# Patch embedding, selective state-space layer and capacity-limited expert feed-forward on tokens

A Trainium2 kernel in raw Bass, and a series of changes to it. Each change is traced through the code, then its result is given.

The kernel takes 64 images as 32 pairs and runs one software-pipelined `body` per pair on each engine, with explicit semaphores that only count upward. A pair's state-space layer is cut into 12 units: TensorE spreads B into `ps_b` (`spread_b`), VectorE forms `bx` in a ring of six `hb` buffers and scans it with decays made by ScalarE, GpSimd multiplies by C (`times_c`), and TensorE sums the states (`state_sum`). The same bodies prepare the next pair's projections and finish the previous pair's output, normalisation and router product. After the last pair the arena is reused for routing under a capacity, and tiles of 256 slots go through the expert layers with a ring of four weight buffers.

## The inputs

The reference program's inputs, by name, type and shape:

~~~text
x: float32 [64, 3, 224, 224]
cls_tok: float32 [1, 1, 192]
L0_tok_W: float32 [192, 768]
L0_tok_b: float32 [192]
L0_attn_W_in: float32 [192, 768]
L0_attn_conv_w: float32 [4, 384, 384]
L0_attn_conv_b: float32 [384]
L0_attn_W_x: float32 [384, 32]
L0_attn_W_dt: float32 [384, 384]
L0_attn_b_dt: float32 [384]
L0_attn_A_log: float32 [384, 16]
L0_attn_D: float32 [384]
L0_attn_W_out: float32 [384, 192]
L0_attn_gamma: float32 [192]
L0_attn_beta: float32 [192]
L0_ffn_switch_w: float32 [192, 8]
L0_ffn_switch_b: float32 [8]
L0_ffn_w1: float32 [8, 192, 768]
L0_ffn_b1: float32 [8, 768]
L0_ffn_w2: float32 [8, 768, 192]
L0_ffn_b2: float32 [8, 192]
~~~

## The kernel

This version passes the check below. Parts that the changes do not touch are left out, as marked.

~~~python
from contextlib import ExitStack
import concourse.bass as bass
from concourse import mybir
F32 = mybir.dt.float32
I32 = mybir.dt.int32
BF16 = mybir.dt.bfloat16
U32 = mybir.dt.uint32
ALU = mybir.AluOpType
ACT = mybir.ActivationFunctionType
AX = mybir.AxisListType
ds = bass.ds
P = 128
IMAGES = 64
PAIRS = IMAGES // 2
PATCHES = 196
L = PATCHES + 1
TOK = IMAGES * L
N2 = 2 * L
H0 = 99
HSTEP = L - H0
DIM = 192
DLO = DIM - P
PD = 768
KP = PD // P
INNER = 384
MB = INNER // P
NS = 16
LEAD = 3
TAPS = 4
E = 8
FF = 768
KF = FF // P
CAP = int(1.25 * TOK / E)
COLS = 2 * IMAGES
TS = 256
TILES = TOK // TS + E
SLOTS = TILES * TS
GRING = 4
FULL = TILES // GRING * GRING
SC = SLOTS // P
NOBODY = 1 << 15
BISECT = 29
EPS = 1e-5
SP = 4
NG = NS // SP
NQ = P // 32
UNITS = MB * NG
BUFS = 6
LAG = 3
REP = 16 * SP
DDU = 16 * MB * NQ
PIECES = (0, 2, 3)
POOL0 = 5
POOL_SET = 8 + 2 * GRING
ARENA = 43800
W_HI = FF + FF // 2
W_DOWN = KF * DIM
def need(eng, sem, count):
    if not isinstance(count, int) or count > 0:
        eng.wait_ge(sem, count)
def build(nc, x, cls_tok, tok_w, tok_b, w_inx, w_zlo, w_zhi, conv_w, conv_b, w_x, w_dt, b_dt, a_log, d_skip, w_out, gamma,
          beta, sw_w, sw_b, w_pack, b2, out):
    rows_dram = nc.dram_tensor("rows_scratch", (TOK, 2 * DIM), F32, kind="Internal").ap()
    slot_dram = nc.dram_tensor("slot_scratch", (SLOTS, 1), I32, kind="Internal").ap()
    gate_dram = nc.dram_tensor("gate_scratch", (TOK, 2), F32, kind="Internal").ap()
    ddu_dram = nc.dram_tensor("delta_du_scratch", (2, MB, 32, 2, NQ, N2), F32, kind="Internal").ap()
    with ExitStack() as ctx:
        def sb(name, shape, dt=F32):
            return ctx.enter_context(nc.sbuf_tensor(name, shape, dt))
        def sem(name):
            return ctx.enter_context(nc.semaphore(name))
# ... lines 72 to 77 left out
        wx = sb("wx", [P, MB, 4, 2 * NS])
        pick = sb("pick", [P, 2 * NG, P], BF16)
        gather_q = sb("gather_q", [P, 32])
        skip = sb("skip", [P, MB, P])
# ... lines 82 to 97 left out
        def carve(parts, *shape):
            n = 1
            for k in shape:
                n *= k
            v = arena[0:parts, at[0]:at[0] + n]
            at[0] += n + n % 2
            if len(shape) == 2:
                v = v.rearrange("p (a b) -> p a b", a=shape[0])
            elif len(shape) == 3:
                v = v.rearrange("p (a b c) -> p a b c", a=shape[0], b=shape[1])
            elif len(shape) == 4:
                v = v.rearrange("p (a b c d) -> p a b c d", a=shape[0], b=shape[1], c=shape[2])
            return v
        patches = carve(P, KP, 2, L)
        h = [carve(H0, 4, DIM) for _ in range(2)]
# ... lines 113 to 115 left out
        t_hi = carve(P, 2, L + 3)
        xz = [carve(P, 2 * MB, N2) for _ in range(2)]
        spv = carve(P, MB, N2)
        spe = carve(P, MB, N2)
        ddu = carve(P, MB, 2, N2)
        delta, du = ddu[:, :, 0, :], ddu[:, :, 1, :]
        rep = [carve(P, 2, NQ, N2) for _ in range(MB)]
        bcf = carve(P, N2)
        c_rep = [carve(P, NG, N2) for _ in range(2)]
        bc3 = [carve(P, L).bitcast(BF16) for _ in range(2)]
        y = carve(P, MB, N2)
        hb_at = at[0]
        hb = [carve(P, NQ, N2) for _ in range(BUFS)]
        rows = [carve(H0, 4, 2 * DIM) for _ in range(2)]
        h2_lo = carve(P, 4, H0)
        h2_hi = carve(P, 4, H0)
        st1, st2, st3 = (carve(H0, 4, 6) for _ in range(3))
        mv1, mv2, mv3 = (carve(H0, 4, 2) for _ in range(3))
        rs1, rs2, rs3 = (carve(H0, 4) for _ in range(3))
        nb1, nb2, nb3 = (carve(H0, 4) for _ in range(3))
        raw_taps = arena[:, hb_at:hb_at + TAPS * MB * INNER].rearrange("p (t k n) -> p t k n", t=TAPS, k=MB)
        raw_win = y.rearrange("p a b -> p (a b)")[:, 0:MB * DIM].rearrange("p (k n) -> p k n", k=MB)
        a_end = at[0]
        at[0] = 0
        ex = carve(H0, COLS, E)
        oh = carve(H0, E, COLS)
        member = carve(H0, E, COLS)
        place = carve(H0, E, COLS)
        sel = carve(H0, E, COLS)
        tot = carve(H0, E, COLS)
# ... lines 146 to 184 left out
        banks = ctx.enter_context(nc.psum_tensor("banks", [P, 8 * 512], F32))
# ... lines 186 to 220 left out
        s_bc3 = sem("bc_parts_ready")
        s_bb = sem("b_spread")
        s_cb = sem("c_spread")
        s_spa = sem("softplus_abs")
        s_spe = sem("softplus_exp")
        s_spt = sem("softplus_rounded")
        s_spc = sem("softplus_rest")
        s_spl = sem("softplus_ln")
        s_spd = sem("softplus_sum")
        s_delta = sem("delta_ready")
        s_du = sem("du_ready")
        s_a = sem("decay_ready")
        s_bx = sem("bx_ready")
        s_scan = sem("scan_done")
        s_mulp = sem("hc_by_gpsimd_ready")
        s_cc = sem("c_copied")
        s_pow = [sem(f"deviation_ready{i}") for i in range(3)]
        s_var = [sem(f"variance_ready{i}") for i in range(3)]
        s_ddu = sem("delta_du_stored")
        s_rep = [sem(f"delta_du_spread{m}") for m in range(MB)]
        s_oev = sem("out_product_copied")
        s_dx = sem("skip_product_done")
        s_onorm = sem("out_normalised")
        s_ysum = sem("state_sum_done")
        s_yev = sem("y_ready")
        s_opmm = sem("out_product_done")
# ... lines 247 to 258 left out
        s_trb_copied = sem("back_transposes_copied")
        s_lgmm = sem("logits_product_done")
        s_lg = sem("logits_ready")
        s_d = sem("dve_step")
# ... lines 263 to 289 left out
        s_put = [sem(f"tile_rows_stored{i}") for i in range(2)]
        CLEAR = 5
        CONSTS = 20
        BC, DT, Z = MB, MB + 1, 2 * MB + 1
        OUT, BT, ROUTE = 3, 20, 22
        TOKS, FT, CS = (10, 11), (16, 17), (14, 15, 18, 19)
        K_OF = (0, 1, 2, 5, 6, 7, 8, 9, 12, 13)
        def kbank(k, odd):
            return ps_k2[(k + odd) % 2]
        def hidden_part(g, f):
            r = g % 2
            if f < 4:
                return ps_hid[r][f % 2][:, f // 2 * TS:(f // 2 + 1) * TS]
            return ps_last[f - 4][:, r * TS:(r + 1) * TS]
        block = ctx.enter_context(nc.Block())
        @block.sync
        def _(sp):
            for dst, src in (
                (wtok[:, :, :], tok_w), (wz_lo[:, :], w_zlo), (wz_hi[0:DLO, :], w_zhi), (wdt[:, :, :], w_dt),
# ... lines 309 to 319 left out
            def load_patches(n):
                need(sp, s_tokmm, 2 * n)
                sp.dma_start(patches[:, :, :, 1:L], x[ds(n, 1)].rearrange("o p k b n -> (o p) k b n")
                             if not isinstance(n, int) else x[n]).then_inc(s_patch, 16)
            def store_rows(n, r):
                sp.wait_ge(s_rows, n + 1)
                t = rows_dram[ds(n * N2, N2), :].rearrange("(b t) d -> t b d", b=2)
                v = rows[r].rearrange("p (b f) d -> p b f d", f=2)
                sp.dma_start(t[0:H0], v[:, :, 0, :]).then_inc(s_stored[r], 16)
                sp.dma_start(t[H0:L], v[1:H0, :, 1, :]).then_inc(s_stored[r], 16)
            def store_ddu(n, r):
                sp.wait_ge(s_du, n + 1)
                for m in range(MB):
                    for q in range(NQ):
                        sp.dma_start(ddu_dram[r, m, :, :, q, :], ddu[q * 32:(q + 1) * 32, m]).then_inc(s_ddu, 16)
                sp.wait_ge(s_ddu, DDU * (n + 1))
                sp.wait_ge(s_clsrow, 16)
            def load_rep(n, r, m):
                need(sp, s_scan, 2 * UNITS * (n - 1) + 2 * NG * (m + 1))
                for j in range(SP):
                    sp.dma_start(rep[m][j * 32:(j + 1) * 32], ddu_dram[r, m]).then_inc(s_rep[m], 16)
            def body(i, r, front, tok):
                if tok:
# ... lines 343 to 368 left out
            def load_expert(k, g):
                need(sp, s_m2, k - GRING + 1)
                need(sp, s_mbias, k - GRING + 1)
                e = sp.value_load(tile_ex[0:1, ds(k, 1)], min_val=0, max_val=E - 1)
                sp.dma_start(wp[g], w_pack[ds(e, 1)].rearrange("o p n -> (o p) n")).then_inc(s_w[g], 16)
                sp.dma_start(b2r[g], b2[ds(e, 1), :].rearrange("o n -> (o n)").partition_broadcast(P)).then_inc(s_w[g], 16)
# ... lines 375 to 377 left out
            def gates_out():
                sp.wait_ge(s_gate, 1)
                g = gate_dram.rearrange("(b t) w -> t b w", t=L)
                v = gates.rearrange("p (b f) w -> p b f w", f=2)
                sp.dma_start(g[0:H0], v[:, :, 0, :]).then_inc(s_gated, 16)
                sp.dma_start(g[H0:L], v[1:H0, :, 1, :]).then_inc(s_gated, 16)
# ... lines 384 to 394 left out
        def _(pool):
# ... lines 396 to 401 left out
            def rstd(n, which):
# ... lines 403 to 405 left out
                pool.wait_ge(s_mv, n + 1)
                pool.tensor_tensor(mv[:, :, 0], mv[:, :, 0], small[0:H0, 1, :], ALU.mult)
                pool.tensor_tensor(mv[:, :, 1], mv[:, :, 1], small[0:H0, 2, :], ALU.add).then_inc(s_var[which - 1], 1)
                pool.wait_ge(s_var[which - 1], n + 1)
                pool.tensor_tensor(rs[:, :], mv[:, :, 1], small[0:H0, 0, :], ALU.pow).then_inc(s_pow[which - 1], 1)
                pool.wait_ge(s_pow[which - 1], n + 1)
                pool.tensor_tensor(nb[:, :], mv[:, :, 0], rs[:, :], ALU.mult).then_inc(s_out, 1)
            def times_c(n, r, u):
                pool.wait_ge(s_scan, 2 * (UNITS * n + u + 1))
                pool.wait_ge(s_cc, NG * n + u % NG + 1)
                v = hb[u % BUFS]
                pool.tensor_tensor(v[:, :, :], v[:, :, :], c_rep[r][:, u % NG].unsqueeze(1).to_broadcast([P, NQ, N2]),
                                   ALU.mult).then_inc(s_mulp, 1)
            def rest_bc(n, r):
                pool.wait_ge(s_gev, 10 * n + BC + 1)
                pool.tensor_tensor(bcf, bcf, bc3[r], ALU.subtract).then_inc(s_bcrest, 1)
            def fill_rows(n, r):
                pool.wait_ge(s_h, 2 * (n + 1))
                need(pool, s_stored[r], 16 * (n - r))
                pool.tensor_tensor(rows[r][:, :, 0:DIM], h[r][:, :, :], bet[:, :].unsqueeze(1).to_broadcast([H0, 4, DIM]),
                                   ALU.add).then_inc(s_hbeta, 1)
            def apply_gamma(n):
                pool.wait_ge(s_onorm, n + 1)
                pool.tensor_tensor(ob[:, :, :], ob[:, :, :], gam[:, :].unsqueeze(1).to_broadcast([H0, 4, DIM]),
                                   ALU.mult).then_inc(s_gam, 1)
            def add_residual(n, r):
                pool.wait_ge(s_gam, n + 1)
                pool.wait_ge(s_hbeta, n + 1)
                pool.tensor_tensor(rows[r][:, :, 0:DIM], rows[r][:, :, 0:DIM], ob[:, :, :], ALU.add).then_inc(s_h2, 1)
            def softplus_rest(n):
                pool.wait_ge(s_spe, n + 1)
                pool.tensor_tensor(spv[:, :, :], spv[:, :, :], spe[:, :, :], ALU.add).then_inc(s_spd, 1)
                pool.wait_ge(s_spd, n + 1)
                pool.wait_ge(s_spt, n + 1)
                pool.tensor_tensor(spv[:, :, :], spv[:, :, :], delta[:, :, :], ALU.subtract).then_inc(s_spc, 1)
            def make_delta(n, r):
                pool.wait_ge(s_spl, n + 1)
                pool.wait_ge(s_spc, n + 1)
                pool.tensor_tensor(delta[:, :, :], spv[:, :, :], du[:, :, :], ALU.add).then_inc(s_delta, 1)
                pool.wait_ge(s_delta, n + 1)
                pool.tensor_tensor(du[:, :, :], delta[:, :, :], xz[r][:, 0:MB, :], ALU.mult).then_inc(s_du, 1)
            def body(i, r, front, tokens):
                back = not isinstance(i, int) or i >= 1
                o = 1 - r
                n = i + 1
                for u in range(UNITS):
# ... lines 452 to 456 left out
                        rstd(i + 2, 1)
                    if u:
                        times_c(i, r, u - 1)
                    elif back:
                        times_c(i - 1, o, UNITS - 1)
                    if u == 2:
                        fill_rows(i, r)
                    if front and u == 5:
                        rest_bc(n, o)
                    if front and u == 7:
                        make_delta(n, o)
                    if back and u == 8:
                        apply_gamma(i - 1)
                        add_residual(i - 1, o)
                    if back and u == 10:
                        rstd(i - 1, 3)
            pool.wait_ge(s_pool0, POOL0)
            rstd(0, 1)
            rstd(1, 1)
# ... lines 476 to 485 left out
            n = PAIRS - 1
            times_c(n, 1, UNITS - 1)
            rstd(n, 2)
            apply_gamma(n)
# ... lines 490 to 516 left out
            def scatter(u, r):
                pool.wait_ge(s_fill, 16)
                pool.wait_ge(s_dest[r], u)
                for c in range(8):
                    pool.indirect_dma_start(
                        out=slot_dram, out_offset=bass.IndirectOffsetOnAxis(ap=sidx[r][:, c:c + 1].bitcast(U32), axis=0),
                        in_=sval[r][:, c:c + 1], in_offset=None, bounds_check=last_slot, oob_is_err=False,
                    ).then_inc(s_scat[r], 16)
# ... lines 525 to 539 left out
            def put(g, u):
                r = g % 2
                pool.wait_ge(s_gated, 32)
                pool.wait_ge(s_mo[g], u)
                for f in range(2):
                    pool.indirect_dma_start(
                        out=out, out_offset=bass.IndirectOffsetOnAxis(ap=pidx[r][:, f:f + 1].bitcast(U32), axis=0),
                        in_=mo[r][:, f, :], in_offset=None, bounds_check=last_token, oob_is_err=False,
                    ).then_inc(s_put[r], 16)
# ... lines 549 to 559 left out
        def _(act):
            act.wait_ge(s_const, 16 * CONSTS)
            act.activation(neg_a[:, :], neg_a[:, :], ACT.Exp).then_inc(s_nega, 1)
            act.wait_ge(s_nega, 1)
            act.activation(neg_a[:, :], neg_a[:, :], ACT.Copy, scale=-1.0).then_inc(s_nega, 1)
            def decays(n, k):
                m, g = k // (2 * NG), k // 2 % NG
                if k % (2 * NG) == 0:
                    act.wait_ge(s_rep[m], REP * (n + 1))
                need(act, s_scan, 2 * UNITS * n + k - 1)
                for f in range(2):
                    q = k % 2 * 2 + f
                    c = (m * NG + g) * NQ + q
                    d = rep[m][:, 0, q, :].rearrange("p (b t) -> p b t", b=2)[:, :, 1:L]
                    o = decay[k % 2][:, f * N2:(f + 1) * N2].rearrange("p (b t) -> p b t", b=2)[:, :, 1:L]
                    ins = act.activation(o, d, ACT.Exp, scale=neg_a[:, c:c + 1])
                ins.then_inc(s_a, 1)
            def normalise(n, dst, src, rs, nb, s_rs, s_out, cs):
                if cs[0] == 0:
                    act.wait_ge(s_rs, n + 1)
                for c in cs:
                    ins = act.activation(dst(c), src(c), ACT.Identity, scale=rs[:, c:c + 1], bias=nb[:, c:c + 1])
                if cs[-1] == 3:
                    ins.then_inc(s_out, 1)
            def front_norm(n, r):
                need(act, s_trf, 2 * n)
                normalise(n, lambda c: hn[:, c, :], lambda c: h[r][:, c, :], rs1, nb1, s_rs1, s_hn, range(4))
            def copy_out(n, o, b):
                act.wait_ge(s_opmm, 2 * n + b + 1)
                if b == 0:
                    need(act, s_h2, n)
                act.activation(ob[:, 2 * b:2 * b + 2, :].rearrange("p f d -> p (f d)"), kbank(OUT + b, o)[0:H0, 0:2 * DIM],
                               ACT.Copy).then_inc(s_oev, 1)
            def out_norm(n, cs):
                normalise(n, lambda c: ob[:, c, :], lambda c: ob[:, c, :], rs2, nb2, s_rs2, s_onorm, cs)
            def row_norm(n, r):
                need(act, s_trb, 2 * (n - 1))
                normalise(n, lambda c: rows[r][:, c, DIM:2 * DIM], lambda c: rows[r][:, c, 0:DIM], rs3, nb3, s_rs3, s_rows,
                          range(4))
            def copy_front_t(n, o, b):
                act.wait_ge(s_trf, 2 * n + b + 1)
                if b == 0:
                    need(act, s_gmm, 10 * n)
                v = kbank(FT[b], o)
                act.activation(t_lo[:, b, 1:L + 1], v[:, 0:L], ACT.Copy)
                act.activation(t_hi[0:DLO, b, 1:L + 1], v[0:DLO, L:2 * L], ACT.Copy)
                act.activation(t_hi[DLO:P, b, 0:L], v[0:DLO, L:2 * L], ACT.Copy).then_inc(s_trf_copied, 1)
            def copy_c(n, r, g):
                act.wait_ge(s_cb, NG * n + g + 1)
                need(act, s_mulp, UNITS * (n - 1))
                act.activation(c_rep[r][:, g], kbank(CS[g], 1 - r)[:, 0:N2], ACT.Copy).then_inc(s_cc, 1)
            def copy_product(n, r, t):
                act.wait_ge(s_gmm, 10 * n + t + 1)
                src = kbank(K_OF[t], 1 - r)[:, 0:N2]
                if t < BC:
                    if t == 0:
                        need(act, s_dx, MB * (n - 1))
                        need(act, s_du, n - 1)
                    ins = act.activation(xz[r][:, t, :], src, ACT.Identity, bias=cb[:, t:t + 1])
                elif t == BC:
                    need(act, s_cb, NG * (n - 1))
                    need(act, s_bb, UNITS * (n - 1))
                    need(act, s_bc3, n)
                    act.activation(bcf, src, ACT.Copy)
                    ins = act.activation(bc3[r], src, ACT.Copy)
                elif t < Z:
                    m = t - DT
                    if m == 0:
                        need(act, s_delta, n)
                    act.activation(spv[:, m, :], src, ACT.Relu, bias=bdt[:, m:m + 1])
                    ins = act.activation(spe[:, m, :], src, ACT.Abs, bias=bdt[:, m:m + 1])
                else:
                    if t == Z:
                        need(act, s_yev, MB * (n - 1))
                    ins = act.activation(xz[r][:, MB + t - Z, :], src, ACT.Copy)
                ins.then_inc(s_gev, 1)
            def middle_bc(n, r):
                act.wait_ge(s_bcrest, n + 1)
                act.activation(bc3[r][DLO:P], bcf[DLO:P], ACT.Copy).then_inc(s_bcmid, 1)
            def silu_x(n, r):
                act.wait_ge(s_gev, 10 * n + BC)
                act.activation(xz[r][:, 0:MB, :], xz[r][:, 0:MB, :], ACT.Silu).then_inc(s_x, 1)
            def silu_z(n, r):
                act.wait_ge(s_gev, 10 * (n + 1))
                act.activation(xz[r][:, MB:2 * MB, :], xz[r][:, MB:2 * MB, :], ACT.Silu).then_inc(s_z, 1)
            def softplus_exp(n):
                act.wait_ge(s_gev, 10 * n + Z)
                act.activation(spe[:, :, :], spe[:, :, :], ACT.Exp, scale=-1.0).then_inc(s_spe, 1)
            def softplus_ln(n):
                act.wait_ge(s_spe, n + 1)
                need(act, s_ddu, DDU * n)
                act.activation(du[:, :, :], spe[:, :, :], ACT.Ln, bias=1.0).then_inc(s_spl, 1)
            def copy_back_t(n, o, b):
                act.wait_ge(s_trb, 2 * n + b + 1)
                if b == 0:
                    need(act, s_lgmm, n)
                v = kbank(BT + b, o)
                act.activation(h2_lo[:, 2 * b:2 * b + 2, :], v[:, 0:2 * H0], ACT.Copy)
                act.activation(h2_hi[0:DLO, 2 * b:2 * b + 2, :], v[0:DLO, 2 * H0:4 * H0], ACT.Copy).then_inc(s_trb_copied, 1)
            def body(i, r, front, tokens):
                back = not isinstance(i, int) or i >= 1
                o = 1 - r
                n = i + 1
                for k in range(2 * UNITS):
                    decays(i, k)
                    if front:
                        for t in {3: (0,), 5: (1,), 7: (2,), 10: (BC,), 11: (DT,), 12: (DT + 1,), 13: (DT + 2,),
                                  14: (Z,), 17: (Z + 1,), 18: (Z + 2,)}.get(k, ()):
                            copy_product(n, o, t)
                        if k == 7:
                            silu_x(n, o)
                    if k == 7:
                        silu_z(i, r)
                    if back and k in (8, 9):
                        copy_out(i - 1, r, k - 8)
# ... lines 675 to 702 left out
            for t in range(10):
# ... lines 704 to 708 left out
                if t == Z - 1:
                    softplus_exp(0)
                    softplus_ln(0)
            for g in range(NG):
                copy_c(0, 0, g)
            front_norm(1, 1)
# ... lines 715 to 719 left out
                body(i, 0, True, True)
                body(i + 1, 1, True, True)
            body(PAIRS - 2, 0, True, False)
            body(PAIRS - 1, 1, False, False)
            n = PAIRS - 1
            copy_out(n, 0, 0)
            copy_out(n, 0, 1)
            out_norm(n, range(4))
            row_norm(n, 1)
            copy_back_t(n, 0, 0)
            copy_back_t(n, 0, 1)
            act.wait_ge(s_exin, 1)
            act.activation(ex, ex, ACT.Exp).then_inc(s_exout, 1)
            def batch(t, r):
                need(act, s_scat[r], 16 * 8 * ((t - r) // 2) if isinstance(t, int) else 64 * (t - r))
                act.activation(sidx[r], desti[:, ds(t * 8, 8)], ACT.Copy)
                act.activation(sval[r], ids[:, ds(t * 8, 8)], ACT.Copy).then_inc(s_dest[r], 1)
            act.wait_ge(s_desti, 1)
            batch(0, 0)
# ... lines 739 to 742 left out
            def tile_copies(k, g):
                act.wait_ge(s_mtr, k + 1)
                need(act, s_m1, k - 1)
                act.activation(g_t[g % 2][:, 0, :], ps_t[:, 0:TS], ACT.Copy)
                act.activation(g_t[g % 2][0:DLO, 1, :], ps_t[0:DLO, TS:2 * TS], ACT.Copy)
                act.activation(g_t[g % 2][DLO:P, 1, :], ps_t[0:DLO, TS:2 * TS], ACT.Copy).then_inc(s_mtc, 1)
            def gelus(k, g):
                b1 = wp[g][:, W_HI + W_DOWN:]
                act.wait_ge(s_m1, k + 1)
                need(act, s_m2, k - 1)
                for f in range(KF):
                    act.activation(hid[g % 2][:, f, :], hidden_part(g, f), ACT.Gelu, bias=b1[:, f:f + 1]).then_inc(s_hid, 1)
            def turn(k, g, copies=True, hidden=True):
                if copies:
                    tile_copies(k + 2, (g + 2) % GRING)
                if hidden:
                    gelus(k + 1, (g + 1) % GRING)
# ... lines 760 to 770 left out
        def _(pe):
# ... lines 772 to 781 left out
            VPROD = n
# ... lines 783 to 791 left out
            def front_t(n, o, b):
                pe.wait_ge(s_hn, n + 1)
                v = kbank(FT[b], o)
                for f in (1, 0):
                    c = f * HSTEP
                    pe.transpose(v[:, c:c + H0], hn[:, 2 * b + f, 0:P], ident[0:H0, 0:H0])
                    mm = pe.transpose(v[0:DLO, L + c:L + c + H0], hn[:, 2 * b + f, P:DIM], ident[0:H0, 0:H0])
                mm.then_inc(s_trf, 1)
            def conv(n, r, t):
# ... lines 801 to 803 left out
                for k in range(TAPS):
                    pe.matmul(v[:, 0:N2], v_lo[:, k, c], t_lo[:, :, k:k + L], start=(k == 0), stop=False)
                for k in range(2):
                    mm = pe.matmul(v[:, 0:N2], v_hi[:, k, c], t_hi[:, :, 2 * k:2 * k + L], start=False, stop=(k == 1))
                mm.then_inc(s_gmm, 1)
            def bc(n, r):
                v = kbank(K_OF[BC], 1 - r)
                pe.wait_ge(s_x, n + 1)
                for k in range(MB):
                    mm = pe.matmul(v[:, 0:N2], wx[:, k].rearrange("p c n -> p (c n)"), xz[r][:, k, :], start=(k == 0),
                                   stop=(k == MB - 1))
                mm.then_inc(s_gmm, 1)
            def dt(n, r, t):
                v = kbank(K_OF[t], 1 - r)
                c = slice((t - DT) * P, (t - DT + 1) * P)
                for k in range(MB):
                    mm = pe.matmul(v[:, 0:N2], wdt[:, k, c], xz[r][:, k, :], start=(k == 0), stop=(k == MB - 1))
                mm.then_inc(s_gmm, 1)
            def z(n, r, t):
                v = kbank(K_OF[t], 1 - r)
                c = slice((t - Z) * P, (t - Z + 1) * P)
                pe.matmul(v[:, 0:N2], wz_lo[:, c], t_lo[:, :, 1:L + 1], start=True, stop=False)
                pe.matmul(v[:, 0:N2], wz_hi[:, c], t_hi[:, :, 1:L + 1], start=False, stop=True).then_inc(s_gmm, 1)
            def spread_b(n, r, u):
                if u == 0:
                    pe.wait_ge(s_bc3, n + 1)
                need(pe, s_bx, UNITS * n + u)
                pe.matmul(ps_b[:, 0:N2], pick[:, u % NG, :], bc3[r], start=True, stop=True).then_inc(s_bb, 1)
            def spread_c(n, r, g):
                pe.wait_ge(s_bc3, n + 1)
                pe.matmul(kbank(CS[g], 1 - r)[:, 0:N2], pick[:, NG + g, :], bc3[r], start=True, stop=True).then_inc(s_cb, 1)
            def state_sum(n, r, u):
                m, g = u // NG, u % NG
                if g == 0:
                    need(pe, s_yev, MB * n + m)
                    pe.wait_ge(s_x, n + 1)
                    pe.matmul(ps_y[:, 0:N2], skip[:, m, :], xz[r][:, m, :], start=True, stop=False,
                              skip_group_check=True).then_inc(s_dx, 1)
                pe.wait_ge(s_mulp, UNITS * n + u + 1)
                for q in range(NQ):
                    mm = pe.matmul(ps_y[q * 32:(q + 1) * 32, 0:N2], gather_q[:, :], hb[u % BUFS][:, q, :], start=False,
                                   stop=(g == NG - 1), skip_group_check=True)
                mm.then_inc(s_ysum, 1)
            def out_product(n, o, b):
                if b == 0:
# ... lines 849 to 856 left out
            def back_t(n, r, o, b):
                pe.wait_ge(s_rows, n + 1)
                v = kbank(BT + b, o)
                for f in range(2):
                    src = rows[r][:, 2 * b + f, DIM:2 * DIM]
                    pe.transpose(v[:, f * H0:(f + 1) * H0], src[:, 0:P], ident[0:H0, 0:H0])
                    mm = pe.transpose(v[0:DLO, (2 + f) * H0:(3 + f) * H0], src[:, P:DIM], ident[0:H0, 0:H0])
                mm.then_inc(s_trb, 1)
            def router(n, o):
                pe.wait_ge(s_trb_copied, 2 * (n + 1))
                for c in range(4):
                    v = kbank(ROUTE, o)[0:H0, c * E:(c + 1) * E]
                    pe.matmul(v, h2_lo[:, c, :], sww_lo[:, :], start=True, stop=False)
                    mm = pe.matmul(v, h2_hi[:, c, :], sww_hi[:, :], start=False, stop=True)
                mm.then_inc(s_lgmm, 1)
            def body(i, r, front, tokens):
                back = not isinstance(i, int) or i >= 1
                o = 1 - r
                n = i + 1
                for u in range(UNITS):
                    if u + 1 < UNITS:
                        spread_b(i, r, u + 1)
                    elif front:
                        spread_b(n, o, 0)
                    if u >= LAG:
                        state_sum(i, r, u - LAG)
                    elif back:
                        state_sum(i - 1, o, UNITS + u - LAG)
                    if front and u == 0:
                        need(pe, s_cc, NG * (i + 1))
                        need(pe, s_trb_copied, 2 * (i - 1))
                        conv(n, o, 0)
# ... lines 889 to 894 left out
                    if back and u == 3:
                        if front:
                            pe.wait_ge(s_gev, 10 * n + 2)
                        else:
                            pe.wait_ge(s_cc, NG * n)
                            pe.wait_ge(s_lg, i - 1)
                        out_product(i - 1, r, 0)
# ... lines 902 to 939 left out
                    if tokens and u == 10:
                        pe.wait_ge(s_cc, NG * n + 1)
                        front_t(i + 2, r, 0)
                        pe.wait_ge(s_cc, NG * n + 2)
                        front_t(i + 2, r, 1)
                    if front and u == 11:
                        if tokens:
                            pe.wait_ge(s_trf_copied, 2 * (i + 2) + 1)
                        else:
                            pe.wait_ge(s_cc, NG * n + 1)
                        spread_c(n, o, 2)
                        if tokens:
                            pe.wait_ge(s_trf_copied, 2 * (i + 3))
                        else:
                            pe.wait_ge(s_cc, NG * n + 2)
                        spread_c(n, o, 3)
                    if back and u == 11:
                        if front:
                            pe.wait_ge(s_cc, NG * n + 3)
                        else:
                            pe.wait_ge(s_oev, 2 * i)
                        back_t(i - 1, o, r, 0)
                        if front:
                            pe.wait_ge(s_cc, NG * n + 4)
                        back_t(i - 1, o, r, 1)
                        router(i - 1, r)
# ... lines 966 to 1020 left out
            def rank(src):
                for half in range(2):
                    v = src.rearrange("p e c -> p (e c)")[:, half * 512:(half + 1) * 512]
                    pe.matmul(ps_k[half][0:H0, :], before, v, start=True, stop=True)
                    mm = pe.matmul(ps_g[half][0:H0, :], every, v, start=True, stop=True)
                mm.then_inc(s_ranked, 1)
# ... lines 1027 to 1037 left out
            def tile_t(k, g):
                pe.wait_ge(s_gat[g], 64 * ((k - g) // GRING + 1) if isinstance(k, int) else 64 // GRING * (k - g) + 64)
                need(pe, s_mtc, k)
                for f in range(2):
                    pe.transpose(ps_t[:, f * P:(f + 1) * P], grow[g][:, f, DIM:DIM + P], ident[:, :])
                    mm = pe.transpose(ps_t[0:DLO, TS + f * P:TS + (f + 1) * P], grow[g][:, f, DIM + P:2 * DIM], ident[:, :])
                mm.then_inc(s_mtr, 1)
            def hidden(k, g):
                pe.wait_ge(s_w[g], 32 * ((k - g) // GRING + 1) if isinstance(k, int) else 32 // GRING * (k - g) + 32)
                pe.wait_ge(s_mtc, k + 1)
                need(pe, s_hid, KF * (k - 1))
# ... lines 1049 to 1071 left out
            def turn(k, g, nxt=True, after=True):
                if nxt:
                    hidden(k + 1, (g + 1) % GRING)
                if after:
                    tile_t(k + 2, (g + 2) % GRING)
                expert_out(k, g)
# ... lines 1078 to 1088 left out
        def _(dve):
# ... lines 1090 to 1112 left out
            for j in range(SP):
                v = slice(j * 32, (j + 1) * 32)
                if j in PIECES:
                    dve.tensor_copy(pick[v, :, :].rearrange("p g (j r) -> p (g j) r", j=SP),
                                    ident[v, v].unsqueeze(2).to_broadcast([32, 32, 32]))
                ins = dve.tensor_copy(gather_q[v, :], ident[v, v])
            for m in range(MB):
                ins = dve.tensor_scalar(skip[:, m, :], ident[:, :], dsk[:, m:m + 1], None, ALU.mult)
            ins.then_inc(s_dve0, 1)
            def embed(n, r, b):
                if b == 0:
                    need(dve, s_hbeta, n - 1)
                dve.wait_ge(s_tokmm, 2 * n + b + 1)
                dve.tensor_tensor(h[r][:, 2 * b:2 * b + 2, :], kbank(TOKS[b], r)[0:H0, 0:2 * DIM].rearrange(
                    "p (f d) -> p f d", f=2), tok_bias[:, :, :], ALU.add).then_inc(s_h, 1)
# ... lines 1128 to 1135 left out
                for c in range(4):
                    ins = dve.bn_aggr(mv[:, c, :], st[:, c, :])
                ins.then_inc(s_mv, 1)
            def front_stats(n, r):
                stats(n, lambda c: h[r][:, c, :], st1, mv1, s_h, 2 * (n + 1), s_rs1, s_st1, s_mv1)
            def bx(n, u):
                m = u // NG
                if u % NG == 0:
                    dve.wait_ge(s_rep[m], REP * (n + 1))
                dve.wait_ge(s_bb, UNITS * n + u + 1)
                need(dve, s_ysum, UNITS * n + u - BUFS + 1)
                dve.tensor_tensor(hb[u % BUFS][:, :, :], rep[m][:, 1],
                                  ps_b[:, 0:N2].unsqueeze(1).to_broadcast([P, NQ, N2]), ALU.mult).then_inc(s_bx, 1)
            def scan(n, k):
                dve.wait_ge(s_a, 2 * UNITS * n + k + 1)
                if k % 2 == 0:
                    dve.wait_ge(s_bx, UNITS * n + k // 2 + 1)
                v = hb[k // 2 % BUFS].rearrange("p q t -> p (q t)")[:, k % 2 * 2 * N2:(k % 2 + 1) * 2 * N2]
                dve.tensor_tensor_scan(v, decay[k % 2], v, 0.0, ALU.mult, ALU.add).then_inc(s_scan, 1)
            def last_bc(n, r):
                v = slice(P - 2 * NS, P)
                dve.wait_ge(s_bcmid, n + 1)
                dve.tensor_tensor(bc3[r][v], bcf[v], bc3[r][v], ALU.subtract).then_inc(s_bc3, 1)
            def take_y(n, r, m):
                dve.wait_ge(s_ysum, UNITS * n + NG * (m + 1))
                if m == 0:
                    dve.wait_ge(s_z, n + 1)
                    need(dve, s_opmm, 2 * n)
                dve.tensor_tensor(y[:, m, :], xz[r][:, MB + m, :], ps_y[:, 0:N2], ALU.mult).then_inc(s_yev, 1)
            def out_stats(n):
                stats(n, lambda c: ob[:, c, :], st2, mv2, s_oev, 2 * (n + 1), s_rs2, s_st2, s_mv2)
            def row_stats(n, r):
                stats(n, lambda c: rows[r][:, c, 0:DIM], st3, mv3, s_h2, n + 1, s_rs3, s_st3, s_mv3)
            def take_logits(n, o):
                dve.wait_ge(s_lgmm, n + 1)
                dve.tensor_tensor(logits[:, ds(4 * n, 4), :], kbank(ROUTE, o)[0:H0, 0:4 * E].rearrange(
                    "p (c e) -> p c e", c=4), swb[:, :].unsqueeze(1).to_broadcast([H0, 4, E]), ALU.add).then_inc(s_lg, 1)
            def softplus_t(n):
                dve.wait_ge(s_spe, n + 1)
                need(dve, s_ddu, DDU * n)
                dve.tensor_scalar(delta[:, :, :], spe[:, :, :], 1.0, -1.0, ALU.add, ALU.add).then_inc(s_spt, 1)
            def body(i, r, front, tokens):
                back = not isinstance(i, int) or i >= 1
                o = 1 - r
                for k in range(2 * UNITS):
                    if k % 2 == 0:
                        bx(i, k // 2)
                    scan(i, k)
                    if k == 0 and (not isinstance(i, int) or i >= 2):
                        take_logits(i - 2, o)
                    if back:
                        if k == 5:
                            take_y(i - 1, o, 2)
                        if k == 9:
                            out_stats(i - 1)
# ... lines 1191 to 1226 left out
            def link(ins):
                steps[0] += 1
                ins.then_inc(s_d, 1)
                dve.wait_ge(s_d, steps[0])
            def by_column(v):
                return v.unsqueeze(1).to_broadcast([H0, E, COLS])
            def by_expert(v):
                return v.unsqueeze(2).to_broadcast([H0, E, COLS])
            def last(v):
                return v.unsqueeze(2).to_broadcast([H0, COLS, E])
            dve.wait_ge(s_stored[0], 16 * PAIRS)
# ... lines 1238 to 1240 left out
            link(dve.tensor_reduce(exv, logits[:, :, :], AX.X, ALU.max))
            dve.tensor_tensor(ex, logits[:, :, :], last(exv), ALU.subtract).then_inc(s_exin, 1)
            dve.wait_ge(s_exout, 1)
            link(dve.tensor_reduce(exv, ex, AX.X, ALU.max))
# ... lines 1245 to 1252 left out
            link(dve.tensor_tensor(oh, oh, by_column(valid), ALU.mult))
            dve.tensor_tensor(member, oh, by_column(prob), ALU.mult).then_inc(s_ohr, 1)
            def ranks(times):
                dve.wait_ge(s_ranked, times)
# ... lines 1257 to 1303 left out
            PER = 5
            def halve(t):
                c = [base + PER * t]
                def chain(ins):
                    c[0] = c[0] + 1
                    ins.then_inc(s_d, 1)
                    dve.wait_ge(s_d, c[0])
# ... lines 1311 to 1329 left out
            link(dve.tensor_tensor(sel, member, by_expert(lo_t), ALU.is_equal))
            dve.tensor_tensor(sel, sel, oh, ALU.mult).then_inc(s_tie, 1)
            ranks(2)
            link(dve.tensor_tensor(place, place, by_expert(room), ALU.is_lt))
# ... lines 1334 to 1338 left out
            link(dve.tensor_scalar(vmax, vmax, -1.0, 1.0, ALU.mult, ALU.add))
            dve.tensor_tensor(gates[:, :, 1], prob, vmax, ALU.mult).then_inc(s_gate, 1)
            def gather_ids(k, g):
                if isinstance(k, int) and k < GRING:
                    done = s_gidx0
                else:
                    done = s_gidx[g]
                    dve.wait_ge(s_mtr, k - GRING + 1)
                dve.tensor_copy(gidx[g], slot_id[:, ds(2 * k, 2)]).then_inc(done, 1)
            def kept_input(k, g, r):
                dve.wait_ge(s_gat[g], 64 * ((k - g) // GRING + 1) if isinstance(k, int) else 64 // GRING * (k - g) + 64)
                for f in range(2):
                    ins = dve.scalar_tensor_tensor(out=mt[r][:, f, :], in0=grow[g][:, f, DIM:2 * DIM],
                                                   scalar=ggate[g][:, f, 1:2], in1=grow[g][:, f, 0:DIM], op0=ALU.mult,
                                                   op1=ALU.add)
                ins.then_inc(s_keepx, 1)
            def finish(k, g, r):
                need(dve, s_put[r], 32 * ((k - r) // 2) if isinstance(k, int) else 16 * (k - r))
                dve.tensor_copy(pidx[r], gidx[g])
                dve.wait_ge(s_w[g], 32 * ((k - g) // GRING + 1) if isinstance(k, int) else 32 // GRING * (k - g) + 32)
                dve.wait_ge(s_m2, k + 1)
                dve.tensor_tensor(mo[r], ps_out[:, 0:2 * DIM].rearrange("p (f d) -> p f d", f=2),
                                  b2r[g].unsqueeze(1).to_broadcast([P, 2, DIM]), ALU.add).then_inc(s_mbias, 1)
                dve.wait_ge(s_mbias, k + 1)
                dve.wait_ge(s_keepx, k + 1)
# ... lines 1364 to 1370 left out
            def tile(k, g, more):
                kept_input(k, g, g % 2)
                finish(k, g, g % 2)
                if more:
                    gather_ids(k + GRING, g)
# ... lines 1376 to 1382 left out
def kernel(x, cls_tok, L0_tok_W, L0_tok_b, L0_attn_W_in, L0_attn_conv_w, L0_attn_conv_b, L0_attn_W_x, L0_attn_W_dt,
# ... lines 1384 to 1389 left out
    def blocks(w, k):
        return a(w).reshape(k, P, -1).transpose(1, 0, 2)
    def column(v, k):
        return a(v).reshape(k, P).T
# ... lines 1394 to 1429 left out
    args = [nc.dram_tensor(k, v.shape, F32, kind="ExternalInput").ap() for k, v in arrays.items()]
    out = nc.dram_tensor("out_tokens", (TOK, DIM), F32, kind="ExternalOutput").ap()
# ... lines 1432 to 1435 left out
~~~

## The check

Each version is built for the chip and then run in the instruction-level simulator with its race detector on. The run must end, and the outputs must be finite and agree with the reference within bounds. A version can fail by a data race (a PSUM bank conflict among them), a semaphore race, a deadlock, NaN or inf, wrong values, a read of memory that it has not written, or a refusal by the build. The simulator fills memory that was never written with NaN and refuses most reads of bytes that still belong to an earlier tile.

## Change 1, to the kernel above

~~~diff
--- before.py
+++ after.py
@@ -47,6 +47,9 @@
 UNITS = MB * NG
 BUFS = 6
 LAG = 3
+KEEP = 1
+BY_POOL = 2 * NG + KEEP
+BXS = UNITS - 1
 REP = 16 * SP
 DDU = 16 * MB * NQ
 PIECES = (0, 2, 3)
@@ -133,6 +136,7 @@
         mv1, mv2, mv3 = (carve(H0, 4, 2) for _ in range(3))
         rs1, rs2, rs3 = (carve(H0, 4) for _ in range(3))
         nb1, nb2, nb3 = (carve(H0, 4) for _ in range(3))
+        b_keep = h2_lo.rearrange("p c t -> p (c t)")[:, 0:N2]
         raw_taps = arena[:, hb_at:hb_at + TAPS * MB * INNER].rearrange("p (t k n) -> p t k n", t=TAPS, k=MB)
         raw_win = y.rearrange("p a b -> p (a b)")[:, 0:MB * DIM].rearrange("p (k n) -> p k n", k=MB)
         a_end = at[0]
@@ -231,6 +235,8 @@
         s_du = sem("du_ready")
         s_a = sem("decay_ready")
         s_bx = sem("bx_ready")
+        s_bxp = sem("bx_by_gpsimd_ready")
+        s_bkeep = sem("b_kept")
         s_scan = sem("scan_done")
         s_mulp = sem("hc_by_gpsimd_ready")
         s_cc = sem("c_copied")
@@ -296,6 +302,8 @@
         K_OF = (0, 1, 2, 5, 6, 7, 8, 9, 12, 13)
         def kbank(k, odd):
             return ps_k2[(k + odd) % 2]
+        def bx_count(n, u):
+            return BXS * n + u - (u > BY_POOL)
         def hidden_part(g, f):
             r = g % 2
             if f < 4:
@@ -416,6 +424,13 @@
                 v = hb[u % BUFS]
                 pool.tensor_tensor(v[:, :, :], v[:, :, :], c_rep[r][:, u % NG].unsqueeze(1).to_broadcast([P, NQ, N2]),
                                    ALU.mult).then_inc(s_mulp, 1)
+            def bx_pool(n):
+                u = BY_POOL
+                pool.wait_ge(s_rep[u // NG], REP * (n + 1))
+                pool.wait_ge(s_bkeep, n + 1)
+                pool.wait_ge(s_ysum, UNITS * n + u - BUFS + 1)
+                pool.tensor_tensor(hb[u % BUFS][:, :, :], rep[u // NG][:, 1], b_keep.unsqueeze(1).to_broadcast([P, NQ, N2]),
+                                   ALU.mult).then_inc(s_bxp, 1)
             def rest_bc(n, r):
                 pool.wait_ge(s_gev, 10 * n + BC + 1)
                 pool.tensor_tensor(bcf, bcf, bc3[r], ALU.subtract).then_inc(s_bcrest, 1)
@@ -463,6 +478,8 @@
                         fill_rows(i, r)
                     if front and u == 5:
                         rest_bc(n, o)
+                    if u == BY_POOL - 3:
+                        bx_pool(i)
                     if front and u == 7:
                         make_delta(n, o)
                     if back and u == 8:
@@ -608,6 +625,10 @@
                 act.wait_ge(s_cb, NG * n + g + 1)
                 need(act, s_mulp, UNITS * (n - 1))
                 act.activation(c_rep[r][:, g], kbank(CS[g], 1 - r)[:, 0:N2], ACT.Copy).then_inc(s_cc, 1)
+            def keep_b(n):
+                act.wait_ge(s_bx, bx_count(n, KEEP) + 1)
+                need(act, s_lgmm, n - 1)
+                act.activation(b_keep, ps_b[:, 0:N2], ACT.Copy).then_inc(s_bkeep, 1)
             def copy_product(n, r, t):
                 act.wait_ge(s_gmm, 10 * n + t + 1)
                 src = kbank(K_OF[t], 1 - r)[:, 0:N2]
@@ -618,7 +639,7 @@
                     ins = act.activation(xz[r][:, t, :], src, ACT.Identity, bias=cb[:, t:t + 1])
                 elif t == BC:
                     need(act, s_cb, NG * (n - 1))
-                    need(act, s_bb, UNITS * (n - 1))
+                    need(act, s_bb, BXS * (n - 1))
                     need(act, s_bc3, n)
                     act.activation(bcf, src, ACT.Copy)
                     ins = act.activation(bc3[r], src, ACT.Copy)
@@ -649,10 +670,11 @@
                 act.wait_ge(s_spe, n + 1)
                 need(act, s_ddu, DDU * n)
                 act.activation(du[:, :, :], spe[:, :, :], ACT.Ln, bias=1.0).then_inc(s_spl, 1)
-            def copy_back_t(n, o, b):
+            def copy_back_t(n, o, b, last=None):
                 act.wait_ge(s_trb, 2 * n + b + 1)
                 if b == 0:
                     need(act, s_lgmm, n)
+                    need(act, s_bxp, n + 2 if last is None else last)
                 v = kbank(BT + b, o)
                 act.activation(h2_lo[:, 2 * b:2 * b + 2, :], v[:, 0:2 * H0], ACT.Copy)
                 act.activation(h2_hi[0:DLO, 2 * b:2 * b + 2, :], v[0:DLO, 2 * H0:4 * H0], ACT.Copy).then_inc(s_trb_copied, 1)
@@ -662,6 +684,8 @@
                 n = i + 1
                 for k in range(2 * UNITS):
                     decays(i, k)
+                    if k == 2 * KEEP + 1:
+                        keep_b(i)
                     if front:
                         for t in {3: (0,), 5: (1,), 7: (2,), 10: (BC,), 11: (DT,), 12: (DT + 1,), 13: (DT + 2,),
                                   14: (Z,), 17: (Z + 1,), 18: (Z + 2,)}.get(k, ()):
@@ -726,7 +750,7 @@
             copy_out(n, 0, 1)
             out_norm(n, range(4))
             row_norm(n, 1)
-            copy_back_t(n, 0, 0)
+            copy_back_t(n, 0, 0, PAIRS)
             copy_back_t(n, 0, 1)
             act.wait_ge(s_exin, 1)
             act.activation(ex, ex, ACT.Exp).then_inc(s_exout, 1)
@@ -827,7 +851,9 @@
             def spread_b(n, r, u):
                 if u == 0:
                     pe.wait_ge(s_bc3, n + 1)
-                need(pe, s_bx, UNITS * n + u)
+                need(pe, s_bx, bx_count(n, u))
+                if u == KEEP + 1:
+                    pe.wait_ge(s_bkeep, n + 1)
                 pe.matmul(ps_b[:, 0:N2], pick[:, u % NG, :], bc3[r], start=True, stop=True).then_inc(s_bb, 1)
             def spread_c(n, r, g):
                 pe.wait_ge(s_bc3, n + 1)
@@ -1148,8 +1174,10 @@
                                   ps_b[:, 0:N2].unsqueeze(1).to_broadcast([P, NQ, N2]), ALU.mult).then_inc(s_bx, 1)
             def scan(n, k):
                 dve.wait_ge(s_a, 2 * UNITS * n + k + 1)
-                if k % 2 == 0:
-                    dve.wait_ge(s_bx, UNITS * n + k // 2 + 1)
+                if k == 2 * BY_POOL:
+                    dve.wait_ge(s_bxp, n + 1)
+                elif k % 2 == 0:
+                    dve.wait_ge(s_bx, bx_count(n, k // 2) + 1)
                 v = hb[k // 2 % BUFS].rearrange("p q t -> p (q t)")[:, k % 2 * 2 * N2:(k % 2 + 1) * 2 * N2]
                 dve.tensor_tensor_scan(v, decay[k % 2], v, 0.0, ALU.mult, ALU.add).then_inc(s_scan, 1)
             def last_bc(n, r):
@@ -1178,7 +1206,7 @@
                 back = not isinstance(i, int) or i >= 1
                 o = 1 - r
                 for k in range(2 * UNITS):
-                    if k % 2 == 0:
+                    if k % 2 == 0 and k != 2 * BY_POOL:
                         bx(i, k // 2)
                     scan(i, k)
                     if k == 0 and (not isinstance(i, int) or i >= 2):
~~~

The change moves the `bx` product of unit `BY_POOL` to GpSimd, fed by `b_keep`, a copy of `ps_b` placed in the space of `h2_lo`. Two things are to be checked: whether `b_keep` stays untouched from `keep_b` until `bx_pool` has read it, and whether the wait on `s_bb` in `copy_product` still comes after every `spread_b` read of `bc3[r]`.

`keep_b(n)` writes `b_keep`, 394 of the 396 columns of `h2_lo`, and `bx_pool(n)` reads it after `pool.wait_ge(s_bkeep, n + 1)`. The other writer is `copy_back_t`. `keep_b(n)` waits for `s_lgmm` at `n - 1`, so `router(n - 2)` has run, and that router's own wait for `s_trb_copied` at `2 * (n - 1)` puts `copy_back_t(n - 2)` earlier still. Pair `n - 1` asks for `s_bxp` at `n + 1`, which needs `bx_pool(n)` finished; the last pair asks for `PAIRS`, one increment per pair. The space is untouched in between. Units 1 and 9 both take `pick[:, 1, :]`, so the copy has the right value.

`spread_b` still runs 12 times per pair, so `BXS * (n - 1)` alone falls short of pair `n - 2`. But `copy_product` for `BC` stands behind `decays(n - 1, 10)`, which needs `s_scan` at `24 * (n - 1) + 9`. Scan 0 of pair `n - 1` therefore ran, after `bx(n - 1, 0)`, which waited for `s_bb` at `12 * (n - 1) + 1`. All 12 reads for pair `n - 2` precede the write of `bc3[r]`.

Verdict: it passes the check.

Result: the version passed the check.

## Change 2, on top of change 1

~~~diff
--- before.py
+++ after.py
@@ -684,7 +684,7 @@
                 n = i + 1
                 for k in range(2 * UNITS):
                     decays(i, k)
-                    if k == 2 * KEEP + 1:
+                    if k == 2 * KEEP:
                         keep_b(i)
                     if front:
                         for t in {3: (0,), 5: (1,), 7: (2,), 10: (BC,), 11: (DT,), 12: (DT + 1,), 13: (DT + 2,),
@@ -901,7 +901,8 @@
                 n = i + 1
                 for u in range(UNITS):
                     if u + 1 < UNITS:
-                        spread_b(i, r, u + 1)
+                        if u + 1 != BY_POOL:
+                            spread_b(i, r, u + 1)
                     elif front:
                         spread_b(n, o, 0)
                     if u >= LAG:
@@ -1168,7 +1169,7 @@
                 m = u // NG
                 if u % NG == 0:
                     dve.wait_ge(s_rep[m], REP * (n + 1))
-                dve.wait_ge(s_bb, UNITS * n + u + 1)
+                dve.wait_ge(s_bb, bx_count(n, u) + 1)
                 need(dve, s_ysum, UNITS * n + u - BUFS + 1)
                 dve.tensor_tensor(hb[u % BUFS][:, :, :], rep[m][:, 1],
                                   ps_b[:, 0:N2].unsqueeze(1).to_broadcast([P, NQ, N2]), ALU.mult).then_inc(s_bx, 1)
~~~

The change drops the `spread_b` call for unit `BY_POOL`, counts `s_bb` in `bx` through `bx_count`, and calls `keep_b` one step earlier. Two things are to be checked: whether every wait on `s_bb` matches the number of `spread_b` calls before it, and whether the `s_bx` wait of `keep_b` can be met with only `decays` up to step `2 * KEEP` issued.

Inside a body `spread_b` is issued for units 1 to 8, 10 and 11, and the `elif front` branch issues unit 0 of the next pair, so a pair raises `s_bb` by 11, which is `BXS`. For units 0 to 8, `bx` waits for `11n + u + 1`, the spreads up to its own. Unit 10 waits for `11n + 10`: nine spreads of units 0 to 8, and its own. Unit 11 waits for `11n + 11`. `copy_product` waits for exactly the pairs up to `n - 2`. Unit 9 reads `b_keep`, so no one misses the dropped spread. Every count matches.

`keep_b` waits for `s_bx` at `11n + 2`, reached by `bx(n, 1)`. On VectorE that product stands behind scans 0 and 1, whose decays 0 and 1 ScalarE has already issued. It needs `spread_b` of unit 1, which TensorE issues at `u == 0` once `bx(n, 0)` is counted, and `s_ysum` at `12n - 4`, units 0 to 7 of the previous pair, issued in that pair's body. TensorE first stops for `s_bkeep` at unit 2, after this. The wait can be met without step 3.

Verdict: it passes the check.

Result: the version passed the check.

## Change 3, on top of change 2

~~~diff
--- before.py
+++ after.py
@@ -750,7 +750,7 @@
             copy_out(n, 0, 1)
             out_norm(n, range(4))
             row_norm(n, 1)
-            copy_back_t(n, 0, 0, PAIRS)
+            copy_back_t(n, 0, 0)
             copy_back_t(n, 0, 1)
             act.wait_ge(s_exin, 1)
             act.activation(ex, ex, ACT.Exp).then_inc(s_exout, 1)
~~~

The change removes the argument `PAIRS` from the closing `copy_back_t` call, so its wait on `s_bxp` uses the default count `n + 2`. Two things are to be checked: whether the closing call writes `h2_lo` only after the last `bx_pool` has read `b_keep`, and whether the increments of `s_bxp` reach the count that this call waits for.

The last `bx_pool`, for pair 31, is what brings `s_bxp` to 32, because `bx_pool(i)` is called once in each pair's body, at `u == BY_POOL - 3`, and there are 32 pairs. The closing call has `n = PAIRS - 1 = 31` and now `last=None`, so it waits for `n + 2 = 33`. Any count above 31 lies after the last read of `b_keep`, so `h2_lo` cannot be overwritten too early.

The count itself is out of reach. For pair 30 the default asks for 32, which `bx_pool(31)` supplies; for pair 31 it asks for the increment of a pair 32 that does not exist. No other instruction raises `s_bxp`. ScalarE's queue is strict FIFO, so both closing `copy_back_t` calls and the `Exp` of `ex` behind them stay unexecuted. `s_trb_copied` stays at 62, while `router` for pair 31 needs 64. `s_lgmm` stays at 31, so `take_logits` for pair 31, which needs 32, never raises `s_lg` to 32. The engines that need the finished logits stop as well, none of them can raise `s_bxp`, and the run deadlocks.

Verdict: it deadlocks.

Result: the version deadlocked.

~~~text
DeadlockException: Deadlock detected!
simulate(): machine quiescent with 59 timeline(s) still parked — deadlock:
  core 0 I-1495: parked on SemWait { wait: SyncWait { sync_type: semaphore, id: 173, ant_name: Some("logits_ready"), wait_mode: sem_ge_imm, wait_value: Some(32), wait_reg: None }, receive_overhead_ns: 35 }
  core 0 I-1496: parked on DeviceAcquire { device: Engine { engine: Pool, component: WAIT_STAGE }, role: OTHER, parts: DeviceParts { mask: 65535, mode: 0 } }
  core 0 I-1497: parked on DeviceAcquire { device: Engine { engine: Pool, component: WAIT_STAGE }, role: OTHER, parts: DeviceParts { mask: 65535, mode: 0 } }
  core 0 I-1498: parked on DeviceAcquire { device: Engine { engine: Pool, component: WAIT_STAGE }, role: OTHER, parts: DeviceParts { mask: 65535, mode: 0 } }
[cut]
~~~

## Change 4, on top of change 2

~~~diff
--- before.py
+++ after.py
@@ -626,7 +626,7 @@
                 need(act, s_mulp, UNITS * (n - 1))
                 act.activation(c_rep[r][:, g], kbank(CS[g], 1 - r)[:, 0:N2], ACT.Copy).then_inc(s_cc, 1)
             def keep_b(n):
-                act.wait_ge(s_bx, bx_count(n, KEEP) + 1)
+                act.wait_ge(s_bb, bx_count(n, KEEP) + 1)
                 need(act, s_lgmm, n - 1)
                 act.activation(b_keep, ps_b[:, 0:N2], ACT.Copy).then_inc(s_bkeep, 1)
             def copy_product(n, r, t):
~~~

The change makes `keep_b` wait on `s_bb`, raised by `spread_b`, in place of `s_bx`, raised by `bx`, before it copies `ps_b`. Two things are to be checked: whether the accesses of `keep_b` and `bx` to the bank of `ps_b` are kept apart in time, and whether `spread_b` for unit `KEEP + 1` overwrites `ps_b` only after both have read it.

`bx(n, 1)` on VectorE reads `ps_b[:, 0:N2]` on all 128 partitions after `s_bb` reaches `bx_count(n, 1) + 1 = 11n + 2`. `keep_b(n)` on ScalarE reads the same columns and now waits for the same count of the same semaphore. Its other wait, on `s_lgmm`, concerns an earlier pair's router. Ahead of it on ScalarE, `decays(n, 2)` needs `s_scan` at `24n + 1`, which covers scan 0 only, while VectorE issues scan 0, scan 1 and then `bx(n, 1)`. `bx` has no wait on `s_bkeep`, so neither reader waits for the other.

The Trainium skill's page "PSUM — Partial Sum Buffer" says that two engines may not access one bank within the same 32-partition quadrant at once, two reads included, and that the hardware does not arbitrate. Nothing keeps these two reads apart, already in pair 0.

`spread_b` of unit 2 waits for `s_bx` at `11n + 2` and for `s_bkeep` at `n + 1`, so the overwrite of `ps_b` does come after both reads. That leaves the unordered pair of reads as a data race on the bank.

Verdict: it fails with a data race.

Result: the version failed with a data race.

~~~text
PsumBankConflict: PSUM bank conflict (core 0): Activation READ(banks) and the earlier DVE READ(banks) both use PSUM bank 4, partitions 0-31, and nothing orders them: the earlier instruction is DVE instruction #53 and engine Activation is only synchronized with DVE instructions through #51. Two engines may not access one 2048-byte PSUM bank within the same 32-partition quadrant at the same time, reads included and whether or not their bytes overlap (here partitions 0-127 on DVE and 0-127 on Activation): the bank is one single-ported RAM per partition and the hardware does not arbitrate. On trn2 the NEFF runs to completion and NRT reports TRAINIUM_NC_ERROR_TYPE_PSUM_COLLISION (NRT_EXEC_COMPLETED_WITH_ERR, code 1004), a colliding read can return corrupted data and a colliding Activation or DVE write is mostly dropped; measured for every pairing of a PE write, an Activation read or write and a DVE read or write in one block, clean across quadrants and across banks. Order the two with a semaphore wait, or put them on different banks. (neuron-cc's scheduler fences such pairs, in a pass concourse does not run; Tile serializes the accesses to each PSUM bank.)
[cut]
~~~

## Change 5, on top of change 2

~~~diff
--- before.py
+++ after.py
@@ -674,7 +674,6 @@
                 act.wait_ge(s_trb, 2 * n + b + 1)
                 if b == 0:
                     need(act, s_lgmm, n)
-                    need(act, s_bxp, n + 2 if last is None else last)
                 v = kbank(BT + b, o)
                 act.activation(h2_lo[:, 2 * b:2 * b + 2, :], v[:, 0:2 * H0], ACT.Copy)
                 act.activation(h2_hi[0:DLO, 2 * b:2 * b + 2, :], v[0:DLO, 2 * H0:4 * H0], ACT.Copy).then_inc(s_trb_copied, 1)
@@ -684,7 +683,7 @@
                 n = i + 1
                 for k in range(2 * UNITS):
                     decays(i, k)
-                    if k == 2 * KEEP:
+                    if k == 2 * KEEP + 1:
                         keep_b(i)
                     if front:
                         for t in {3: (0,), 5: (1,), 7: (2,), 10: (BC,), 11: (DT,), 12: (DT + 1,), 13: (DT + 2,),
~~~

The change removes the wait on `s_bxp` from `copy_back_t` and calls `keep_b` one step later, at `2 * KEEP + 1`. Two things are to be checked: whether the remaining waits order every `copy_back_t` write of `h2_lo` after the `bx_pool` read of `b_keep`, and whether `s_bkeep` at its later place still releases `spread_b` without a circular wait.

In body `i`, `copy_back_t(i - 1, ...)` still waits for `s_trb` at `2 * (i - 1) + 1`, raised by `back_t` at TensorE step `u == 11`. At `u == 10` TensorE issued `spread_b` of unit 11, which needs `s_bx` at `11i + 10`, so `bx(i, 10)` is done. VectorE issues that product behind scan 18, which waits for `s_bxp` at `i + 1`. The Trainium skill's page "PSUM — Partial Sum Buffer" gives VectorE a strict FIFO queue and matmuls program order, so `bx_pool(i)` has read `b_keep` before the copy starts. The closing call stands on ScalarE's FIFO behind `decays(31, 23)`, whose `s_scan` count covers scan 18 of pair 31. Both cases stay ordered.

`keep_b(n)` now follows `decays(n, 3)`, which needs scans 0 and 1. Those need `bx(n, 0)` and decays 0 and 1. The `s_bx` count `11n + 2` needs `bx(n, 1)`, fed by `spread_b` of unit 1 at `u == 0`. None of these needs `spread_b` of unit 2, the one that waits for `s_bkeep`, so no wait closes on itself.

Verdict: it passes the check.

Result: the version passed the check.

## Change 6, on top of change 2

~~~diff
--- before.py
+++ after.py
@@ -626,7 +626,7 @@
                 need(act, s_mulp, UNITS * (n - 1))
                 act.activation(c_rep[r][:, g], kbank(CS[g], 1 - r)[:, 0:N2], ACT.Copy).then_inc(s_cc, 1)
             def keep_b(n):
-                act.wait_ge(s_bx, bx_count(n, KEEP) + 1)
+                act.wait_ge(s_bb, bx_count(n, KEEP) + 1)
                 need(act, s_lgmm, n - 1)
                 act.activation(b_keep, ps_b[:, 0:N2], ACT.Copy).then_inc(s_bkeep, 1)
             def copy_product(n, r, t):
@@ -684,7 +684,7 @@
                 n = i + 1
                 for k in range(2 * UNITS):
                     decays(i, k)
-                    if k == 2 * KEEP:
+                    if k == 2 * KEEP + 1:
                         keep_b(i)
                     if front:
                         for t in {3: (0,), 5: (1,), 7: (2,), 10: (BC,), 11: (DT,), 12: (DT + 1,), 13: (DT + 2,),
~~~

The change makes `keep_b` wait on `s_bb` in place of `s_bx` and calls it one step later, at `2 * KEEP + 1`. Two things are to be checked: whether `ps_b` still holds the spread of unit `KEEP` when `keep_b` reads it, and whether the reads of that bank by `keep_b` and `bx` cannot overlap.

`spread_b` of unit 1 raises `s_bb` to `11n + 2`, the count `bx_count(n, KEEP) + 1` that `keep_b` waits for, so the bank has been filled for unit `KEEP`. The next write to `ps_b` is `spread_b` of unit 2, and it waits for `s_bkeep` at `n + 1`, which only `keep_b(n)` raises. The bank therefore still holds the right spread when `keep_b` reads it.

The second reader is `bx(n, 1)`, released on VectorE by the same `s_bb` count. `keep_b` now stands behind `decays(n, 3)`, whose `s_scan` wait is `24n + 3 - 1 = 24n + 2`: scans 0 and 1. VectorE issues scan 0, scan 1, then `bx(n, 1)`, so the later step reaches up to scan 1, which comes before `bx(n, 1)`, and not to `bx(n, 1)` itself. `bx` in turn waits for nothing from `keep_b`.

Both reads cover partitions 0 to 127 of one bank. The Trainium skill's page "PSUM — Partial Sum Buffer" counts simultaneous ScalarE and VectorE reads of one bank and quadrant as a collision, so these unordered reads are a data race.

Verdict: it fails with a data race.

Result: the version failed with a data race.

~~~text
PsumBankConflict: PSUM bank conflict (core 0): Activation READ(banks) and the earlier DVE READ(banks) both use PSUM bank 4, partitions 0-31, and nothing orders them: the earlier instruction is DVE instruction #53 and engine Activation is only synchronized with DVE instructions through #52. Two engines may not access one 2048-byte PSUM bank within the same 32-partition quadrant at the same time, reads included and whether or not their bytes overlap (here partitions 0-127 on DVE and 0-127 on Activation): the bank is one single-ported RAM per partition and the hardware does not arbitrate. On trn2 the NEFF runs to completion and NRT reports TRAINIUM_NC_ERROR_TYPE_PSUM_COLLISION (NRT_EXEC_COMPLETED_WITH_ERR, code 1004), a colliding read can return corrupted data and a colliding Activation or DVE write is mostly dropped; measured for every pairing of a PE write, an Activation read or write and a DVE read or write in one block, clean across quadrants and across banks. Order the two with a semaphore wait, or put them on different banks. (neuron-cc's scheduler fences such pairs, in a pass concourse does not run; Tile serializes the accesses to each PSUM bank.)
[cut]
~~~
